# A change to a kernel

A Trainium2 kernel in raw Bass. Each change is traced through the code before it is run; then its result is given, and at the end why.

## The inputs

From the reference program:

~~~python
kernel_name = 'mk_seq_preln_d1_jaxref_r8_e4fd31'
_drawn_inputs = setup_inputs
def setup_inputs(seed: int=0):
    np.random.seed(seed)
    _w = jnp.asarray
    def _L0_attn_setup():
        import jax, jax.numpy as jnp
        import numpy as np
        HIDDEN = 256
        NUM_HEADS = 16
        HEAD_DIM = 128
        WINDOW = 128
        ROPE_THETA = 10000.0
        B, L = (1, 512)
        def _apply_rotary(x, cos, sin):
            d2 = x.shape[-1] // 2
            x1, x2 = (x[..., :d2], x[..., d2:])
            return jnp.concatenate([x1 * cos - x2 * sin, x2 * cos + x1 * sin], axis=-1)
        key = jax.random.key(seed)
        k0, k1, k2, k3, k4 = jax.random.split(key, 5)
        s = 1.0 / np.sqrt(HIDDEN)
        return {'hidden_states': jax.random.normal(k0, (B, L, HIDDEN), dtype=jnp.float32), 'wq': jax.random.normal(k1, (HIDDEN, NUM_HEADS * HEAD_DIM), dtype=jnp.float32) * s, 'wk': jax.random.normal(k2, (HIDDEN, NUM_HEADS * HEAD_DIM), dtype=jnp.float32) * s, 'wv': jax.random.normal(k3, (HIDDEN, NUM_HEADS * HEAD_DIM), dtype=jnp.float32) * s, 'wo': jax.random.normal(k4, (NUM_HEADS * HEAD_DIM, HIDDEN), dtype=jnp.float32) * s}
    _L0_attn_in = _L0_attn_setup()
    def _L0_ffn_setup():
        import jax, jax.numpy as jnp
        import numpy as np
        EPS = 1e-08
        def _bit_quant(w):
            scale = jnp.maximum(jnp.mean(jnp.abs(w)), EPS)
            w_ternary = jnp.clip(jnp.round(w / scale), -1.0, 1.0)
            return w + jax.lax.stop_gradient(w_ternary - w)
        key = jax.random.key(seed)
        k = jax.random.split(key, 5)
        emb, dff = (256, 1024)
        B, S = (4, 256)
        x = jax.random.normal(k[0], (B, S, emb), dtype=jnp.float32)
        w1 = jax.random.normal(k[1], (dff, emb), dtype=jnp.float32) * 0.02
        b1 = jax.random.normal(k[2], (dff,), dtype=jnp.float32) * 0.02
        w2 = jax.random.normal(k[3], (emb, dff), dtype=jnp.float32) * 0.02
        b2 = jax.random.normal(k[4], (emb,), dtype=jnp.float32) * 0.02
        return {'x': x, 'w1': w1, 'b1': b1, 'w2': w2, 'b2': b2}
    _L0_ffn_in = _L0_ffn_setup()
    _d = {'L0_attn_hidden_states': _L0_attn_in['hidden_states'], 'L0_attn_wq': _L0_attn_in['wq'], 'L0_attn_wk': _L0_attn_in['wk'], 'L0_attn_wv': _L0_attn_in['wv'], 'L0_attn_wo': _L0_attn_in['wo'], 'L0_ffn_w1': _L0_ffn_in['w1'], 'L0_ffn_b1': _L0_ffn_in['b1'], 'L0_ffn_w2': _L0_ffn_in['w2'], 'L0_ffn_b2': _L0_ffn_in['b2']}
    _x0 = _d['L0_attn_hidden_states']
    _d['L0_attn_hidden_states'] = jax.random.normal(jax.random.fold_in(jax.random.key(seed), 1), (1, 1024, 256), dtype=_x0.dtype)
    del _x0
    return _d
def setup_inputs(seed=0):
    import zlib
    import numpy as np
    out = dict(_drawn_inputs(seed))
    spreads = {}
    factors = {'L0_ffn_b1': 42.62, 'L0_ffn_b2': 64.0}
    for name, (base, spread) in spreads.items():
        noise = np.random.default_rng([zlib.crc32(name.encode()), seed]).standard_normal(out[name].shape)
        drawn = base * np.exp(spread * noise) if base else spread * noise
        out[name] = jnp.asarray(drawn.astype(out[name].dtype))
    for name, factor in factors.items():
        out[name] = (out[name] * factor).astype(out[name].dtype)
    return out
~~~

## The kernel

This version passes the check below. Parts that the changes do not touch are left out, as marked.

~~~python
from contextlib import ExitStack
import concourse.bass as bass
from concourse import mybir
P = 128
ALU = mybir.AluOpType
ACT = mybir.ActivationFunctionType
AX = mybir.AxisListType
F32 = mybir.dt.float32
F32R = mybir.dt.float32r
BIG = 3.4028234663852886e38
def preln_block_kernel(nc, x, wq, wk, wv, wo, w1t, b1, w2t, b2, cos_t, sin_t, in_prev, mask_t, ident, out):
    T, D = x.shape
    HD = P
    HEADS = wq.shape[1] // HD
    PAIRS = HEADS // 2
    NT = T // P
    KD = D // P
    F = w1t.shape[1]
    NF = F // P
    HALF = T // 2
    SCALE = float(HD) ** -0.5
    EPS_LN = 1e-5
    EPS_Q = 1e-8
    NW = D * F
    CHUNKS = 4 * HEADS
    LAST = 8 * PAIRS - 1
    assert T == 1024 and D == 256 and F == 1024
    with ExitStack() as ctx:
        def sb(name, shape, dt=F32):
            return ctx.enter_context(nc.sbuf_tensor(name, shape, dt))
        def bank(name):
            return ctx.enter_context(nc.psum_tensor(name, [P, 512], F32))
        def sem(name):
            return ctx.enter_context(nc.semaphore(name))
        xres = sb("xres", [P, NT, D])
# ... lines 36 to 53 left out
        nothing = sb("nothing", [P, P])
        ident_sb = sb("ident_sb", [P, P])
        probs = [sb(f"probs{i}", [P, 2, P]) for i in range(2)]
# ... lines 57 to 59 left out
        rinv = sb("rinv", [P, 2, 2])
        probsT = sb("probsT", [P, 2, 2, P])
        v_sb = sb("v_sb", [P, NT, 2 * HD])
        gT_hi = sb("gT_hi", [P, NF, T], F32R)
        gT_lo = sb("gT_lo", [P, NF, T], F32R)
        def rot_hi(a, w):
            return gT_hi[:, 2 * a + w]
        def rot_lo(a, w):
            return gT_lo[:, 2 * a + w]
        def oT_hi(a):
            return gT_hi[:, 4 + a]
        def oT_lo(a):
            return gT_lo[:, 4 + a]
        w1_raw = sb("w1_raw", [P, KD * F])
# ... lines 74 to 82 left out
        minus_half = sb("minus_half", [P, NT])
        mean_ones = sb("mean_ones", [P, P])
        abs_sum = sb("abs_sum", [P, 2, 4])
        mean_abs = sb("mean_abs", [P, 2])
        thr = sb("thr", [P, 2, 2])
        gelu_tmp = turn
        final = xnorm
        PR = [bank(f"PR{i}") for i in range(2)]
        SC = [bank(f"SC{i}") for i in range(2)]
        PT = bank("PT")
        OT = bank("OT")
        VB = bank("VB")
        WB = bank("WB")
        x_in = [sem(f"x_in{i}") for i in range(4)]
        tab_in = sem("tab_in")
        mask_in = sem("mask_in")
        ident_in = sem("ident_in")
        bias_in = sem("bias_in")
        w12_in = [sem(f"w{k + 1}_in") for k in range(2)]
# ... lines 102 to 133 left out
        rinv_done = sem("rinv_done")
        scaled = sem("scaled")
        pt_done = sem("pt_done")
        pt_masked = sem("pt_masked")
        pv_done = sem("pv_done")
        othi_done = sem("othi_done")
        otlo_done = sem("otlo_done")
        v_done = sem("v_done")
        v_copied = sem("v_copied")
        wo_done = sem("wo_done")
        wo_added = sem("wo_added")
# ... lines 145 to 159 left out
        def half_of(c):
            return slice((c // 2) * HALF, (c // 2 + 1) * HALF)
        def before(s, d=1):
            return ((s - d) % 8) // 4, (s - d) % 4
        def glo_count(k):
            return k // 4 + 1 if k % 4 == 3 else k - k // 4 + 1
        block = ctx.enter_context(nc.Block())
        @block.sync
        def _(sp):
            xv = x.rearrange("(t p) d -> p t d", p=P)
            ov = out.rearrange("(t p) d -> p t d", p=P)
            def load_head(head, a):
                for w, src in ((0, wq), (1, wk)):
                    s = src.rearrange("(k p) n -> p k n", p=P)
                    sp.dma_start(qk_raw[a][:, w], s[:, :, bass.ds(head * HD, HD)]).then_inc(qk_in[a], 16)
            def load_v(pair):
                s = wv.rearrange("(k p) n -> p k n", p=P)
                sp.dma_start(v_raw[:], s[:, :, bass.ds(pair * 2 * HD, 2 * HD)]).then_inc(v_in, 16)
            def load_o(pair):
                s = wo[bass.ds(pair * 2 * HD, 2 * HD), :].rearrange("(a p) n -> p a n", p=P)
                sp.dma_start(o_raw[:], s).then_inc(o_in, 16)
            def swap(m, c):
                sp.wait_ge(proj_copied, m + 1)
                for to, fr in ((0, HD // 2), (HD // 2, 0)):
                    sp.dma_start(swapped[c][to:to + HD // 2, :],
                                 turn[c][fr:fr + HD // 2, :]).then_inc(swap_in[c], 16)
            def pair_steps(pair, ahead):
                for s in range(8):
                    if not (ahead == 0 and s >= 4):
                        swap(8 * pair + s + 4, s % 4)
                    if s == 2 and ahead == 2:
                        sp.wait_ge(qklo_done, 2 * pair + 3)
                        load_head(2 * pair + 4, 0)
                    if s == 6 and ahead == 2:
                        sp.wait_ge(qklo_done, 2 * pair + 4)
                        load_head(2 * pair + 5, 1)
                    if s == 4 and ahead == 2:
                        sp.wait_ge(vlo_done, pair + 2)
                        load_v(pair + 2)
                    if s == 7 and ahead >= 1:
                        sp.wait_ge(olo_done, pair + 1)
                        load_o(pair + 1)
            for i in range(4):
                sp.dma_start(xres[:, 2 * i:2 * i + 2], xv[:, 2 * i:2 * i + 2]).then_inc(x_in[i], 16)
                if i == 0:
                    sp.dma_start(ident_sb[:], ident).then_inc(ident_in, 16)
# ... lines 206 to 228 left out
            sp.dma_start(b1_sb[:], b1).then_inc(bias_in, 16)
            sp.dma_start(b2_sb[:], b2.rearrange("(a d) -> a d", a=1).broadcast_to([P, D])).then_inc(bias_in, 16)
            pair_steps(0, 2)
            with sp.Fori(1, PAIRS - 2) as pair:
# ... lines 233 to 240 left out
        def _(pe):
            mm = nc.tensor.matmul
            def transpose_x(ln, half):
                banks = (SC, PR)[ln]
                for kd in range(KD):
                    if half == 1:
                        pe.wait_ge(xt_lo_done, ln * 4 + kd + 1)
                    if kd == 0:
                        pe.wait_ge(xn_ready, ln * NT + half * 4 + 4)
                    for t in range(4):
                        last = nc.tensor.transpose(banks[kd][:, t * P:(t + 1) * P],
                                                   xnorm[:, half * 4 + t, kd * P:(kd + 1) * P], ident_sb[:])
                    last.then_inc(xt_ready, 1)
            def project(head, a, c, m):
                if c == 0:
                    pe.wait_ge(qklo_done, head + 1)
                if not (isinstance(m, int) and m < 2):
                    pe.wait_ge(proj_copied, m - 1)
                n = 0
                for kd in range(KD):
                    for wt, xt in ((qk_lo[a], xT_hi), (qk_hi[a], xT_lo), (qk_hi[a], xT_hi)):
                        last = mm(PR[c % 2][:], wt[:, c % 2, kd], xt[:, kd, half_of(c)],
                                  start=(n == 0), stop=(n == 3 * KD - 1))
                        n += 1
                last.then_inc(proj_done, 1)
            def project_v(pair, c, v):
                if c == 0:
                    pe.wait_ge(vlo_done, pair + 1)
                if not (isinstance(v, int) and v == 0):
                    pe.wait_ge(v_copied, v)
                if isinstance(v, int) and v == 4:
                    pe.wait_ge(mean_read, 2)
                for i in range(2):
                    t = 2 * c + i
                    n = 0
                    for kd in range(KD):
                        for xt, wt in ((xT_hi, v_lo), (xT_lo, v_hi), (xT_hi, v_hi)):
                            last = mm(VB[:, i * 256:(i + 1) * 256], xt[:, kd, t * P:(t + 1) * P], wt[:, kd],
                                      start=(n == 0), stop=(n == 3 * KD - 1))
                            n += 1
                last.then_inc(v_done, 1)
            def scores(n, head, a, j):
                if j == 0:
                    pe.wait_ge(rotlo_done, 4 * head + 2)
                if j == 2:
                    pe.wait_ge(rotlo_done, 4 * head + 4)
                if not (isinstance(n, int) and n < 2):
                    pe.wait_ge(exp_done, 2 * n - 2)
                for i in range(2):
                    t = 2 * j + i
                    k0 = max(t - 1, 0)
                    o0 = i * 256 + (k0 - t + 1) * P
                    terms = ((rot_lo(a, 0), rot_hi(a, 1)), (rot_hi(a, 0), rot_lo(a, 1)), (rot_hi(a, 0), rot_hi(a, 1)))
                    for p_, (q, k) in enumerate(terms):
                        last = mm(SC[j % 2][:, o0:(i + 1) * 256], q[:, t * P:(t + 1) * P], k[:, k0 * P:(t + 1) * P],
                                  start=(p_ == 0), stop=(p_ == 2))
                last.then_inc(scores_done, 1)
            def transpose_probs(n, j):
                pe.wait_ge(scaled, n + 1)
                if not (isinstance(n, int) and n == 0):
                    pe.wait_ge(pt_masked, n)
                for i in range(2):
                    last = nc.tensor.transpose(PT[:, i * P:(i + 1) * P], probs[j % 2][:, i], ident_sb[:])
                last.then_inc(pt_done, 1)
            def weigh_v(n, pair, a, j):
                pe.wait_ge(pt_masked, n + 1)
                pe.wait_ge(v_copied, 4 * pair + j + 1)
                if not (isinstance(n, int) and n == 0):
                    pe.wait_ge(otlo_done, n)
                for i in range(2):
                    t = 2 * j + i
                    b0 = 1 if t == 0 else 0
                    for b in range(b0, 2):
                        last = mm(OT[:, i * P:(i + 1) * P], v_sb[:, t - 1 + b, a * HD:(a + 1) * HD],
                                  probsT[:, i, b], start=(b == b0), stop=(b == 1))
                last.then_inc(pv_done, 1)
            def project_out(pair, c, w):
                if c == 0:
                    pe.wait_ge(olo_done, pair + 1)
                pe.wait_ge(otlo_done, 8 * pair + 5 + c)
                if not (isinstance(w, int) and w == 0):
                    pe.wait_ge(wo_added, w)
                for i in range(2):
                    t = 2 * c + i
                    n = 0
                    for a in range(2):
                        for ot, wt in ((oT_hi(a), o_lo), (oT_lo(a), o_hi), (oT_hi(a), o_hi)):
                            last = mm(WB[:, i * 256:(i + 1) * 256], ot[:, t * P:(t + 1) * P], wt[:, a],
                                      start=(n == 0), stop=(n == 5))
                            n += 1
                last.then_inc(wo_done, 1)
            def means_of_abs():
                pe.wait_ge(abs_done, 2)
                pe.wait_ge(v_copied, 4)
                mm(VB[:, 0:8], mean_ones[:], abs_sum[:].rearrange("p k i -> p (k i)"),
                   start=True, stop=True).then_inc(mean_done, 1)
            def pair_steps(pair, first, last):
                for s in range(8):
                    n = 8 * pair + s
                    a, j = s // 4, s % 4
                    pa, pj = before(s)
                    scores(n, 2 * pair + a, a, j)
                    if not (first and s == 0):
                        transpose_probs(n - 1, pj)
                    if not (last and s >= 4):
                        project(2 * pair + a + 1, 1 - a, j, n + 4)
                    if not (first and s == 0):
                        weigh_v(n - 1, pair if s > 0 else pair - 1, pa, pj)
                    if s < 2:
                        project_v(pair, 2 + s, 4 * pair + 2 + s)
                    if s >= 6 and not last:
                        project_v(pair + 1, s - 6, 4 * pair + s - 2)
                    if s < 4 and not first:
                        project_out(pair - 1, s, 4 * pair - 4 + s)
                    if s == 4 and first:
                        means_of_abs()
                    if s >= 6 and last:
                        project_out(pair, s - 6, 4 * pair + s - 6)
            pe.wait_ge(ident_in, 16)
            transpose_x(0, 0)
            pe.wait_ge(xt_lo_done, 2)
            project(0, 0, 0, 0)
            project(0, 0, 1, 1)
            transpose_x(0, 1)
            project_v(0, 0, 0)
            project_v(0, 1, 1)
            pe.wait_ge(xt_lo_done, 4)
            project(0, 0, 2, 2)
            project(0, 0, 3, 3)
            pair_steps(0, True, False)
            with pe.Fori(1, PAIRS - 1) as pair:
                pair_steps(pair, False, False)
            pair_steps(PAIRS - 1, False, True)
            transpose_probs(LAST, 3)
            project_out(PAIRS - 1, 2, 4 * PAIRS - 2)
            transpose_x(1, 0)
            weigh_v(LAST, PAIRS - 1, 1, 3)
            project_out(PAIRS - 1, 3, 4 * PAIRS - 1)
            hb = [SC[0], SC[1], PT, VB]
            pe.wait_ge(tern_done, 2)
            for half in range(2):
                pe.wait_ge(xt_lo_done, 4 + 2 * half + 2)
                for f in range(NF):
                    k = half * NF + f
                    if k >= 4:
                        pe.wait_ge(gelu_done, k - 3)
                    for kd in range(KD):
                        for p_, xt in enumerate((xT_lo, xT_hi)):
                            last = mm(hb[k % 4][:], w1_sb[:, kd, f * P:(f + 1) * P],
                                      xt[:, kd, half * HALF:(half + 1) * HALF],
                                      start=(kd == 0 and p_ == 0), stop=(kd == KD - 1 and p_ == 1))
                    last.then_inc(h_done, 1)
                    if k == 1:
                        transpose_x(1, 1)
            yb = [OT, WB, PR[0], PR[1]]
            for c in range(NT // 2):
                pe.wait_ge(glo_done[0], (c // 2 + 1) * (NF - NF // 4))
                pe.wait_ge(glo_done[1], (c // 2 + 1) * (NF // 4))
                for i in range(2):
                    t = 2 * c + i
                    for f in range(NF):
                        for p_, gt in enumerate((gT_lo, gT_hi)):
                            last = mm(yb[c][:, i * 256:(i + 1) * 256], gt[:, f, t * P:(t + 1) * P], w2_sb[:, f],
                                      start=(f == 0 and p_ == 0), stop=(f == NF - 1 and p_ == 1))
                last.then_inc(y_done, 1)
        @block.scalar
        def _(act):
            copy = nc.scalar.copy
            def xt_hi(ln, half):
                banks = (SC, PR)[ln]
                for kd in range(KD):
                    act.wait_ge(xt_ready, ln * 4 + half * 2 + kd + 1)
                    copy(xT_hi[:, kd, half * HALF:(half + 1) * HALF], banks[kd][:]).then_inc(xt_hi_done, 1)
            def qkhi(a, loads, head, reused):
                act.wait_ge(qk_in[a], 32 * loads)
                if reused:
                    act.wait_ge(proj_done, 4 * (head - 1))
                copy(qk_hi[a][:], qk_raw[a][:]).then_inc(qkhi_done, 1)
            def vhi(pair, reused):
                act.wait_ge(v_in, 16 * (pair + 1))
                if reused:
                    act.wait_ge(v_done, 4 * pair)
                copy(v_hi[:], v_raw[:]).then_inc(vhi_done, 1)
            def ohi(pair, reused):
                act.wait_ge(o_in, 16 * (pair + 1))
                if reused:
                    act.wait_ge(wo_done, 4 * pair)
                copy(o_hi[:], o_raw[:]).then_inc(ohi_done, 1)
            def copy_proj(c, m):
                act.wait_ge(proj_done, m + 1)
                if not (isinstance(m, int) and m < 4):
                    act.wait_ge(rotlo_done, m - 3)
                copy(turn[c][:], PR[c % 2][:]).then_inc(proj_copied, 1)
            def rothi(a, c, m):
                act.wait_ge(rot_done, m + 1)
                copy(rot_hi(a, c % 2)[:, half_of(c)], turn[c][:]).then_inc(rothi_done, 1)
            def exps(n, j):
                act.wait_ge(negmax_done, n + 1)
                for i in range(2):
                    nc.scalar.activation(probs[j % 2][:, i], SC[j % 2][:, i * 256 + P:(i + 1) * 256], ACT.Exp,
                                         bias=negmax[:, j % 2, i:i + 1], scale=SCALE,
                                         accum_out=rowsum[:, j % 2, i:i + 1]).then_inc(exp_done, 1)
            def copy_v(c, v):
                act.wait_ge(v_done, v + 1)
                copy(v_sb[:, 2 * c:2 * c + 2], VB[:].rearrange("p (t n) -> p t n", t=2)).then_inc(v_copied, 1)
            def ot_hi(n, a, j):
                act.wait_ge(pv_done, n + 1)
                copy(oT_hi(a)[:, 2 * j * P:(2 * j + 2) * P], OT[:, 0:256]).then_inc(othi_done, 1)
            def abs_sums(k):
                act.wait_ge(w12_in[k], 16)
                raw = (w1_raw, w2_raw)[k]
                dest = (w1_sb, w2_sb)[k][:].rearrange("p a b -> p (a b)")
                for i in range(4):
                    cs = slice(i * NW // P // 4, (i + 1) * NW // P // 4)
                    last = nc.scalar.activation(dest[:, cs], raw[:, cs], ACT.Abs, accum_out=abs_sum[:, k, i:i + 1])
                last.then_inc(abs_done, 1)
            def pair_steps(pair, first, last):
                for s in range(8):
                    n = 8 * pair + s
                    m = n + 4
                    a, j = s // 4, s % 4
                    if not (last and s >= 6):
                        a2, c2 = before(s + 4, 2)
                        rothi(a2, c2, m - 2)
                    exps(n, j)
                    if not (last and s >= 4):
                        copy_proj(j, m)
                    if not (first and s == 0):
                        ot_hi(n - 1, *before(s))
                    if s < 2:
                        copy_v(2 + s, 4 * pair + 2 + s)
                    if s >= 6 and not last:
                        copy_v(s - 6, 4 * pair + s - 2)
                    if s == 1 and not last:
                        qkhi(0, pair + 2, 2 * pair + 2, True)
                    if s == 5 and not last:
                        qkhi(1, pair + 2, 2 * pair + 3, True)
                    if s == 3 and not last:
                        vhi(pair + 1, True)
                    if s == (4 if last else 6):
                        ohi(pair, not first)
                    if s in (2, 3) and first:
                        abs_sums(s - 2)
            nc.scalar.preload_act_table(ACT.Exp)
            qkhi(0, 1, 0, False)
            xt_hi(0, 0)
            vhi(0, False)
            copy_proj(0, 0)
            copy_proj(1, 1)
            xt_hi(0, 1)
            qkhi(1, 1, 1, False)
            copy_v(0, 0)
            copy_v(1, 1)
            copy_proj(2, 2)
            rothi(0, 0, 0)
            copy_proj(3, 3)
            rothi(0, 1, 1)
            pair_steps(0, True, False)
            with act.Fori(1, PAIRS - 1) as pair:
                pair_steps(pair, False, False)
            pair_steps(PAIRS - 1, False, True)
            xt_hi(1, 0)
            ot_hi(LAST, 1, 3)
            nc.scalar.preload_act_table(ACT.Gelu)
            act.wait_ge(bias_in, 32)
            hb = [SC[0], SC[1], PT, VB]
            for k in range(2 * NF):
                f = k % NF
                act.wait_ge(h_done, k + 1)
                if k >= 4:
                    act.wait_ge(glo_done[1 if k % 4 == 3 else 0], glo_count(k - 4))
                nc.scalar.activation(gelu_tmp[k % 4][:], hb[k % 4][:], ACT.Gelu,
                                     bias=b1_sb[:, f:f + 1]).then_inc(gelu_done, 1)
                if k == 2:
                    xt_hi(1, 1)
        @block.vector
        def _(dve):
            tt = nc.vector.tensor_tensor
            def norm_stats(ln, half):
                hs = slice(half * 4, half * 4 + 4)
                for t in range(half * 4, half * 4 + 4):
                    if ln == 0 and t % 2 == 0:
                        dve.wait_ge(x_in[t // 2], 16)
                    if ln == 1 and t % 2 == 0:
                        dve.wait_ge(wo_added, 4 * PAIRS - 3 + t // 2)
                    nc.vector.bn_stats(stats[:, t], xres[:, t]).then_inc(bn_done, 1)
                for t in range(half * 4, half * 4 + 4):
                    dve.wait_ge(bn_done, ln * NT + t + 1)
                    nc.vector.bn_aggr(mv[:, t], stats[:, t]).then_inc(aggr_done, 1)
                dve.wait_ge(aggr_done, ln * NT + half * 4 + 4)
                nc.vector.tensor_scalar(var_eps[:, hs], mv[:, hs, 1], EPS_LN, None, ALU.add).then_inc(var_ready, 1)
            def normalise(ln, half):
                dve.wait_ge(rstd_ready, 2 * ln + half + 1)
                for t in range(half * 4, half * 4 + 4):
                    nc.vector.tensor_scalar(xnorm[:, t], xres[:, t], mv[:, t, 0:1], rstd[:, t:t + 1],
                                            ALU.subtract, ALU.mult).then_inc(xn_ready, 1)
            def xt_lo(ln, half):
                banks = (SC, PR)[ln]
                hs = slice(half * HALF, (half + 1) * HALF)
                for kd in range(KD):
                    dve.wait_ge(xt_hi_done, ln * 4 + half * 2 + kd + 1)
                    tt(xT_lo[:, kd, hs], banks[kd][:], xT_hi[:, kd, hs].bitcast(F32),
                       ALU.subtract).then_inc(xt_lo_done, 1)
            def times_cos(c, m, swaps):
                dve.wait_ge(swap_in[c], 32 * swaps)
                tt(turn[c][:], turn[c][:], cos_sb[:, half_of(c)], ALU.mult).then_inc(cos_done, 1)
            def rotlo(a, c, m):
                dve.wait_ge(rothi_done, m + 1)
                tt(rot_lo(a, c % 2)[:, half_of(c)], turn[c][:], rot_hi(a, c % 2)[:, half_of(c)].bitcast(F32),
                   ALU.subtract).then_inc(rotlo_done, 1)
            def merge(n, j, first_in_loop):
                if first_in_loop:
                    dve.wait_ge(scores_done, n + 1)
                    nc.vector.memset(rowsum[:, j % 2], 0.0)
                else:
                    dve.wait_ge(mask_in, 32)
                    dve.wait_ge(scores_done, n + 1)
                sc = SC[j % 2][:].rearrange("p (i b k) -> p i b k", i=2, b=2)
                if j == 0:
                    nc.vector.copy_predicated(sc[:, 0, 1], in_prev_sb[:], nothing[:])
                    nc.vector.copy_predicated(sc[:, 1, 1], in_prev_sb[:], sc[:, 1, 0]).then_inc(merged, 1)
                else:
                    nc.vector.copy_predicated(sc[:, :, 1], in_prev_sb[:].unsqueeze(1).broadcast_to([P, 2, P]),
                                              sc[:, :, 0]).then_inc(merged, 1)
                dve.wait_ge(merged, n + 1)
                nc.vector.tensor_reduce(rowmax[:, j % 2], sc[:, :, 1], AX.X, ALU.max).then_inc(max_done, 1)
                dve.wait_ge(max_done, n + 1)
                nc.vector.tensor_scalar(negmax[:, j % 2], rowmax[:, j % 2], -SCALE, None,
                                        ALU.mult).then_inc(negmax_done, 1)
            def scale_probs(n, j):
                dve.wait_ge(exp_done, 2 * n + 2)
                nc.vector.reciprocal(rinv[:, j % 2], rowsum[:, j % 2]).then_inc(rinv_done, 1)
                dve.wait_ge(rinv_done, n + 1)
                for i in range(2):
                    last = nc.vector.tensor_scalar(probs[j % 2][:, i], probs[j % 2][:, i],
                                                   rinv[:, j % 2, i:i + 1], None, ALU.mult)
                last.then_inc(scaled, 1)
            def mask_pt(n):
                dve.wait_ge(pt_done, n + 1)
                if not (isinstance(n, int) and n == 0):
                    dve.wait_ge(pv_done, n)
                tt(probsT[:], PT[:, 0:256].rearrange("p (i q) -> p i q", i=2).unsqueeze(2).broadcast_to([P, 2, 2, P]),
                   mask_sb[:].unsqueeze(1).broadcast_to([P, 2, 2, P]), ALU.mult).then_inc(pt_masked, 1)
            def ot_lo(n, a, j):
                dve.wait_ge(othi_done, n + 1)
                ts = slice(2 * j * P, (2 * j + 2) * P)
                tt(oT_lo(a)[:, ts], OT[:, 0:256], oT_hi(a)[:, ts].bitcast(F32), ALU.subtract).then_inc(otlo_done, 1)
            def add_out(c, w):
                dve.wait_ge(wo_done, w + 1)
                ts = slice(2 * c, 2 * c + 2)
                tt(xres[:, ts], WB[:].rearrange("p (t d) -> p t d", t=2), xres[:, ts], ALU.add).then_inc(wo_added, 1)
            def thresholds():
                dve.wait_ge(mean_done, 1)
                for k in range(2):
                    nc.vector.tensor_reduce(mean_abs[:, k:k + 1], VB[:, 4 * k:4 * k + 4], AX.X,
                                            ALU.add).then_inc(mean_read, 1)
                dve.wait_ge(mean_read, 2)
                nc.vector.tensor_scalar(thr[:, :, 0], mean_abs[:], EPS_Q, 0.5, ALU.max, ALU.mult)
                nc.vector.tensor_scalar(thr[:, :, 1], mean_abs[:], EPS_Q, -0.5, ALU.max, ALU.mult).then_inc(thr_done, 1)
            def pair_steps(pair, first, last):
                for s in range(8):
                    n = 8 * pair + s
                    m = n + 4
                    j = s % 4
                    merge(n, j, s < 2 and not isinstance(n, int))
                    if not (first and s == 0):
                        mask_pt(n - 1)
                    if not (last and s >= 6):
                        rotlo(*before(s + 4, 2), m - 2)
                    scale_probs(n, j)
                    if not (last and s >= 5):
                        c1 = (s - 1) % 4
                        times_cos(c1, m - 1, 2 * pair + (s + 3) // 4 + 1)
                    if not (first and s == 0):
                        ot_lo(n - 1, *before(s))
                    if s < 4 and not first:
                        add_out(s, 4 * pair - 4 + s)
                    if s == 5 and first:
                        thresholds()
                    if s >= 6 and last:
                        add_out(s - 6, 4 * pair + s - 6)
            nc.vector.memset(mean_ones[:], 1.0 / NW)
            nc.vector.memset(minus_half[:], -0.5).then_inc(consts_set, 1)
            norm_stats(0, 0)
            normalise(0, 0)
            norm_stats(0, 1)
            xt_lo(0, 0)
            normalise(0, 1)
            xt_lo(0, 1)
            dve.wait_ge(tab_in, 32)
            times_cos(0, 0, 1)
            times_cos(1, 1, 1)
            rotlo(0, 0, 0)
            times_cos(2, 2, 1)
            rotlo(0, 1, 1)
            dve.wait_ge(nothing_set, 1)
            dve.wait_ge(mask_in, 32)
            pair_steps(0, True, False)
            with dve.Fori(1, PAIRS - 1) as pair:
                pair_steps(pair, False, False)
            pair_steps(PAIRS - 1, False, True)
            norm_stats(1, 0)
            mask_pt(LAST)
            normalise(1, 0)
            add_out(2, 4 * PAIRS - 2)
            ot_lo(LAST, 1, 3)
            xt_lo(1, 0)
            add_out(3, 4 * PAIRS - 1)
            norm_stats(1, 1)
            normalise(1, 1)
            def ghi(k):
                hs = slice((k // NF) * HALF, (k // NF + 1) * HALF)
                dve.wait_ge(gelu_done, k + 1)
                nc.vector.tensor_copy(gT_hi[:, k % NF, hs], gelu_tmp[k % 4][:]).then_inc(ghi_done, 1)
            def glo(k):
                hs = slice((k // NF) * HALF, (k // NF + 1) * HALF)
                dve.wait_ge(ghi_done, k + 1)
                tt(gT_lo[:, k % NF, hs], gelu_tmp[k % 4][:], gT_hi[:, k % NF, hs].bitcast(F32),
                   ALU.subtract).then_inc(glo_done[0], 1)
            ghi(0)
            for k in range(2 * NF):
                if k + 1 < 2 * NF:
                    ghi(k + 1)
                if k % 4 != 3:
                    glo(k)
                if k == 1:
                    xt_lo(1, 1)
            yb = [OT, WB, PR[0], PR[1]]
            dve.wait_ge(b2_added, NT)
            for c in range(NT // 2):
                dve.wait_ge(y_done, c + 1)
                tt(final[:, 2 * c:2 * c + 2], yb[c][:].rearrange("p (t d) -> p t d", t=2), xres[:, 2 * c:2 * c + 2],
                   ALU.add).then_inc(fin_done, 1)
        @block.gpsimd
        def _(pool):
            tt = nc.gpsimd.tensor_tensor
            def rsqrt(ln, half):
                hs = slice(half * 4, half * 4 + 4)
                pool.wait_ge(var_ready, 2 * ln + half + 1)
                tt(rstd[:, hs], var_eps[:, hs], minus_half[:, hs], ALU.pow).then_inc(rstd_ready, 1)
            def qklo(a, head):
                pool.wait_ge(qkhi_done, head + 1)
                tt(qk_lo[a][:], qk_raw[a][:], qk_hi[a][:].bitcast(F32), ALU.subtract).then_inc(qklo_done, 1)
            def vlo(pair):
                pool.wait_ge(vhi_done, pair + 1)
                tt(v_lo[:], v_raw[:], v_hi[:].bitcast(F32), ALU.subtract).then_inc(vlo_done, 1)
            def olo(pair):
                pool.wait_ge(ohi_done, pair + 1)
                tt(o_lo[:], o_raw[:], o_hi[:].bitcast(F32), ALU.subtract).then_inc(olo_done, 1)
            def rotate(c, m, swaps):
                pool.wait_ge(swap_in[c], 32 * swaps)
                tt(swapped[c][:], swapped[c][:], sin_sb[:, half_of(c)], ALU.mult).then_inc(sin_done, 1)
                pool.wait_ge(cos_done, m + 1)
                pool.wait_ge(sin_done, m + 1)
                tt(turn[c][:], turn[c][:], swapped[c][:], ALU.add).then_inc(rot_done, 1)
            def ternary(part):
                k, part = part // 3, part % 3
                raw = (w1_raw, w2_raw)[k]
                dest = (w1_sb, w2_sb)[k][:].rearrange("p a b -> p (a b)")
                if part == 0:
                    pool.wait_ge(thr_done, 1)
                    nc.gpsimd.tensor_scalar(dest, raw[:], thr[:, k, 1:2], None, ALU.is_lt).then_inc(below_done, 1)
                if part == 1:
                    nc.gpsimd.tensor_scalar(raw[:], raw[:], thr[:, k, 0:1], None, ALU.is_gt).then_inc(above_done, 1)
                if part == 2:
                    pool.wait_ge(below_done, k + 1)
                    pool.wait_ge(above_done, k + 1)
                    tt(dest, raw[:], dest.bitcast(F32), ALU.subtract).then_inc(tern_done, 1)
            def pair_steps(pair, first, last):
                for s in range(8):
                    m = 8 * pair + s + 4
                    if not (last and s >= 5):
                        rotate((s - 1) % 4, m - 1, 2 * pair + (s + 3) // 4 + 1)
                    if s == 1 and not last:
                        qklo(0, 2 * pair + 2)
                    if s == 5 and not last:
                        qklo(1, 2 * pair + 3)
                    if s == 3 and not last:
                        vlo(pair + 1)
                    if s == (4 if last else 6):
                        olo(pair)
                    if last and s < 6:
                        ternary(s)
# ... lines 724 to 741 left out
            for k in range(2 * NF):
                hs = slice((k // NF) * HALF, (k // NF + 1) * HALF)
                if k % 4 == 3:
                    pool.wait_ge(ghi_done, k + 1)
                    tt(gT_lo[:, k % NF, hs], gelu_tmp[k % 4][:], gT_hi[:, k % NF, hs].bitcast(F32),
                       ALU.subtract).then_inc(glo_done[1], 1)
                if k < NT:
                    pool.wait_ge(xn_ready, NT + k + 1)
                    tt(xres[:, k], xres[:, k], b2_sb[:], ALU.add).then_inc(b2_added, 1)
def tables(T, HD):
    import numpy as np
    inv_freq = (np.float32(1.0) / np.power(np.float32(10000.0), np.arange(0, HD, 2, dtype=np.float32) / np.float32(HD))).astype(np.float32)
    freqs = np.arange(T, dtype=np.float32)[:, None] * inv_freq[None, :]
    c, s = np.cos(freqs).astype(np.float32).T, np.sin(freqs).astype(np.float32).T
    q = np.arange(HD)[:, None]
    k = np.arange(HD)[None, :]
    prev = k > q
    mask_t = np.concatenate([prev.T, ~prev.T], 1)
    return {"cos_t": np.concatenate([c, c], 0), "sin_t": np.concatenate([-s, s], 0),
            "in_prev": prev.astype(np.int32), "mask_t": mask_t.astype(np.float32), "ident": np.eye(HD, dtype=np.float32)}
def kernel(L0_attn_hidden_states, L0_attn_wq, L0_attn_wk, L0_attn_wv, L0_attn_wo, L0_ffn_w1, L0_ffn_b1, L0_ffn_w2,
# ... lines 763 to 772 left out
    args = {k: nc.dram_tensor(f"in_{k}", v.shape, mybir.dt.from_np(v.dtype), kind="ExternalInput").ap()
            for k, v in arrays.items()}
    out = nc.dram_tensor("out_y", x[0].shape, F32, kind="ExternalOutput").ap()
# ... lines 776 to 779 left out
~~~

## The check

Each version is built for the chip and then run in the instruction-level simulator with its race detector on. The run must end, and the outputs must be finite and agree with the reference within bounds. A version can fail by a data race, a semaphore race, a deadlock, NaN or inf, wrong values, a read of memory that it has not written, or a refusal by the build. The simulator fills memory that was never written with NaN and refuses most reads of bytes that still belong to an earlier tile.

## Change 1, to the kernel above

~~~diff
--- before.py
+++ after.py
@@ -89,9 +89,10 @@
         final = xnorm
         PR = [bank(f"PR{i}") for i in range(2)]
         SC = [bank(f"SC{i}") for i in range(2)]
-        PT = bank("PT")
-        OT = bank("OT")
-        VB = bank("VB")
+        PO = bank("PO")
+        PT = PO[:, 0:256]
+        OT = PO[:, 256:512]
+        VB = [bank(f"VB{i}") for i in range(2)]
         WB = bank("WB")
         x_in = [sem(f"x_in{i}") for i in range(4)]
         tab_in = sem("tab_in")
@@ -266,8 +267,8 @@
             def project_v(pair, c, v):
                 if c == 0:
                     pe.wait_ge(vlo_done, pair + 1)
-                if not (isinstance(v, int) and v == 0):
-                    pe.wait_ge(v_copied, v)
+                if not (isinstance(v, int) and v < 2):
+                    pe.wait_ge(v_copied, v - 1)
                 if isinstance(v, int) and v == 4:
                     pe.wait_ge(mean_read, 2)
                 for i in range(2):
@@ -275,7 +276,7 @@
                     n = 0
                     for kd in range(KD):
                         for xt, wt in ((xT_hi, v_lo), (xT_lo, v_hi), (xT_hi, v_hi)):
-                            last = mm(VB[:, i * 256:(i + 1) * 256], xt[:, kd, t * P:(t + 1) * P], wt[:, kd],
+                            last = mm(VB[c % 2][:, i * 256:(i + 1) * 256], xt[:, kd, t * P:(t + 1) * P], wt[:, kd],
                                       start=(n == 0), stop=(n == 3 * KD - 1))
                             n += 1
                 last.then_inc(v_done, 1)
@@ -331,31 +332,31 @@
                 last.then_inc(wo_done, 1)
             def means_of_abs():
                 pe.wait_ge(abs_done, 2)
-                pe.wait_ge(v_copied, 4)
-                mm(VB[:, 0:8], mean_ones[:], abs_sum[:].rearrange("p k i -> p (k i)"),
+                pe.wait_ge(v_copied, 3)
+                mm(VB[0][:, 0:8], mean_ones[:], abs_sum[:].rearrange("p k i -> p (k i)"),
                    start=True, stop=True).then_inc(mean_done, 1)
             def pair_steps(pair, first, last):
                 for s in range(8):
                     n = 8 * pair + s
                     a, j = s // 4, s % 4
                     pa, pj = before(s)
-                    scores(n, 2 * pair + a, a, j)
                     if not (first and s == 0):
                         transpose_probs(n - 1, pj)
+                    scores(n, 2 * pair + a, a, j)
+                    if 1 <= s <= 4 and not first:
+                        project_out(pair - 1, s - 1, 4 * pair - 5 + s)
+                    if s == 0:
+                        project_v(pair, 3, 4 * pair + 3)
+                    if s >= 5 and not last:
+                        project_v(pair + 1, s - 5, 4 * pair + s - 1)
                     if not (last and s >= 4):
                         project(2 * pair + a + 1, 1 - a, j, n + 4)
                     if not (first and s == 0):
                         weigh_v(n - 1, pair if s > 0 else pair - 1, pa, pj)
-                    if s < 2:
-                        project_v(pair, 2 + s, 4 * pair + 2 + s)
-                    if s >= 6 and not last:
-                        project_v(pair + 1, s - 6, 4 * pair + s - 2)
-                    if s < 4 and not first:
-                        project_out(pair - 1, s, 4 * pair - 4 + s)
                     if s == 4 and first:
                         means_of_abs()
-                    if s >= 6 and last:
-                        project_out(pair, s - 6, 4 * pair + s - 6)
+                    if s == 7 and last:
+                        project_out(pair, 0, 4 * pair)
             pe.wait_ge(ident_in, 16)
             transpose_x(0, 0)
             pe.wait_ge(xt_lo_done, 2)
@@ -365,6 +366,7 @@
             project_v(0, 0, 0)
             project_v(0, 1, 1)
             pe.wait_ge(xt_lo_done, 4)
+            project_v(0, 2, 2)
             project(0, 0, 2, 2)
             project(0, 0, 3, 3)
             pair_steps(0, True, False)
@@ -372,11 +374,12 @@
                 pair_steps(pair, False, False)
             pair_steps(PAIRS - 1, False, True)
             transpose_probs(LAST, 3)
+            project_out(PAIRS - 1, 1, 4 * PAIRS - 3)
+            weigh_v(LAST, PAIRS - 1, 1, 3)
             project_out(PAIRS - 1, 2, 4 * PAIRS - 2)
             transpose_x(1, 0)
-            weigh_v(LAST, PAIRS - 1, 1, 3)
             project_out(PAIRS - 1, 3, 4 * PAIRS - 1)
-            hb = [SC[0], SC[1], PT, VB]
+            hb = [SC[0], SC[1], VB[0], VB[1]]
             pe.wait_ge(tern_done, 2)
             for half in range(2):
                 pe.wait_ge(xt_lo_done, 4 + 2 * half + 2)
@@ -392,7 +395,7 @@
                     last.then_inc(h_done, 1)
                     if k == 1:
                         transpose_x(1, 1)
-            yb = [OT, WB, PR[0], PR[1]]
+            yb = [PO, WB, PR[0], PR[1]]
             for c in range(NT // 2):
                 pe.wait_ge(glo_done[0], (c // 2 + 1) * (NF - NF // 4))
                 pe.wait_ge(glo_done[1], (c // 2 + 1) * (NF // 4))
@@ -440,12 +443,18 @@
                     nc.scalar.activation(probs[j % 2][:, i], SC[j % 2][:, i * 256 + P:(i + 1) * 256], ACT.Exp,
                                          bias=negmax[:, j % 2, i:i + 1], scale=SCALE,
                                          accum_out=rowsum[:, j % 2, i:i + 1]).then_inc(exp_done, 1)
+            def scale_probs(n, j):
+                act.wait_ge(rinv_done, n + 1)
+                for i in range(2):
+                    last = nc.scalar.activation(probs[j % 2][:, i], probs[j % 2][:, i], ACT.Copy,
+                                                scale=rinv[:, j % 2, i:i + 1])
+                last.then_inc(scaled, 1)
             def copy_v(c, v):
                 act.wait_ge(v_done, v + 1)
-                copy(v_sb[:, 2 * c:2 * c + 2], VB[:].rearrange("p (t n) -> p t n", t=2)).then_inc(v_copied, 1)
+                copy(v_sb[:, 2 * c:2 * c + 2], VB[c % 2][:].rearrange("p (t n) -> p t n", t=2)).then_inc(v_copied, 1)
             def ot_hi(n, a, j):
                 act.wait_ge(pv_done, n + 1)
-                copy(oT_hi(a)[:, 2 * j * P:(2 * j + 2) * P], OT[:, 0:256]).then_inc(othi_done, 1)
+                copy(oT_hi(a)[:, 2 * j * P:(2 * j + 2) * P], OT).then_inc(othi_done, 1)
             def abs_sums(k):
                 act.wait_ge(w12_in[k], 16)
                 raw = (w1_raw, w2_raw)[k]
@@ -465,10 +474,13 @@
                     exps(n, j)
                     if not (last and s >= 4):
                         copy_proj(j, m)
+                    scale_probs(n, j)
                     if not (first and s == 0):
                         ot_hi(n - 1, *before(s))
-                    if s < 2:
-                        copy_v(2 + s, 4 * pair + 2 + s)
+                    if s == 0 and not first:
+                        copy_v(2, 4 * pair + 2)
+                    if s == 1:
+                        copy_v(3, 4 * pair + 3)
                     if s >= 6 and not last:
                         copy_v(s - 6, 4 * pair + s - 2)
                     if s == 1 and not last:
@@ -491,6 +503,7 @@
             qkhi(1, 1, 1, False)
             copy_v(0, 0)
             copy_v(1, 1)
+            copy_v(2, 2)
             copy_proj(2, 2)
             rothi(0, 0, 0)
             copy_proj(3, 3)
@@ -503,7 +516,7 @@
             ot_hi(LAST, 1, 3)
             nc.scalar.preload_act_table(ACT.Gelu)
             act.wait_ge(bias_in, 32)
-            hb = [SC[0], SC[1], PT, VB]
+            hb = [SC[0], SC[1], VB[0], VB[1]]
             for k in range(2 * NF):
                 f = k % NF
                 act.wait_ge(h_done, k + 1)
@@ -567,24 +580,19 @@
                 dve.wait_ge(max_done, n + 1)
                 nc.vector.tensor_scalar(negmax[:, j % 2], rowmax[:, j % 2], -SCALE, None,
                                         ALU.mult).then_inc(negmax_done, 1)
-            def scale_probs(n, j):
+            def inverse_sum(n, j):
                 dve.wait_ge(exp_done, 2 * n + 2)
                 nc.vector.reciprocal(rinv[:, j % 2], rowsum[:, j % 2]).then_inc(rinv_done, 1)
-                dve.wait_ge(rinv_done, n + 1)
-                for i in range(2):
-                    last = nc.vector.tensor_scalar(probs[j % 2][:, i], probs[j % 2][:, i],
-                                                   rinv[:, j % 2, i:i + 1], None, ALU.mult)
-                last.then_inc(scaled, 1)
             def mask_pt(n):
                 dve.wait_ge(pt_done, n + 1)
                 if not (isinstance(n, int) and n == 0):
                     dve.wait_ge(pv_done, n)
-                tt(probsT[:], PT[:, 0:256].rearrange("p (i q) -> p i q", i=2).unsqueeze(2).broadcast_to([P, 2, 2, P]),
+                tt(probsT[:], PT.rearrange("p (i q) -> p i q", i=2).unsqueeze(2).broadcast_to([P, 2, 2, P]),
                    mask_sb[:].unsqueeze(1).broadcast_to([P, 2, 2, P]), ALU.mult).then_inc(pt_masked, 1)
             def ot_lo(n, a, j):
                 dve.wait_ge(othi_done, n + 1)
                 ts = slice(2 * j * P, (2 * j + 2) * P)
-                tt(oT_lo(a)[:, ts], OT[:, 0:256], oT_hi(a)[:, ts].bitcast(F32), ALU.subtract).then_inc(otlo_done, 1)
+                tt(oT_lo(a)[:, ts], OT, oT_hi(a)[:, ts].bitcast(F32), ALU.subtract).then_inc(otlo_done, 1)
             def add_out(c, w):
                 dve.wait_ge(wo_done, w + 1)
                 ts = slice(2 * c, 2 * c + 2)
@@ -592,7 +600,7 @@
             def thresholds():
                 dve.wait_ge(mean_done, 1)
                 for k in range(2):
-                    nc.vector.tensor_reduce(mean_abs[:, k:k + 1], VB[:, 4 * k:4 * k + 4], AX.X,
+                    nc.vector.tensor_reduce(mean_abs[:, k:k + 1], VB[0][:, 4 * k:4 * k + 4], AX.X,
                                             ALU.add).then_inc(mean_read, 1)
                 dve.wait_ge(mean_read, 2)
                 nc.vector.tensor_scalar(thr[:, :, 0], mean_abs[:], EPS_Q, 0.5, ALU.max, ALU.mult)
@@ -602,23 +610,23 @@
                     n = 8 * pair + s
                     m = n + 4
                     j = s % 4
-                    merge(n, j, s < 2 and not isinstance(n, int))
                     if not (first and s == 0):
                         mask_pt(n - 1)
+                    merge(n, j, s < 2 and not isinstance(n, int))
                     if not (last and s >= 6):
                         rotlo(*before(s + 4, 2), m - 2)
-                    scale_probs(n, j)
+                    inverse_sum(n, j)
                     if not (last and s >= 5):
                         c1 = (s - 1) % 4
                         times_cos(c1, m - 1, 2 * pair + (s + 3) // 4 + 1)
                     if not (first and s == 0):
                         ot_lo(n - 1, *before(s))
-                    if s < 4 and not first:
-                        add_out(s, 4 * pair - 4 + s)
+                    if 1 <= s <= 4 and not first:
+                        add_out(s - 1, 4 * pair - 5 + s)
                     if s == 5 and first:
                         thresholds()
-                    if s >= 6 and last:
-                        add_out(s - 6, 4 * pair + s - 6)
+                    if s == 7 and last:
+                        add_out(0, 4 * pair)
             nc.vector.memset(mean_ones[:], 1.0 / NW)
             nc.vector.memset(minus_half[:], -0.5).then_inc(consts_set, 1)
             norm_stats(0, 0)
@@ -639,11 +647,12 @@
             with dve.Fori(1, PAIRS - 1) as pair:
                 pair_steps(pair, False, False)
             pair_steps(PAIRS - 1, False, True)
+            mask_pt(LAST)
+            add_out(1, 4 * PAIRS - 3)
             norm_stats(1, 0)
-            mask_pt(LAST)
             normalise(1, 0)
+            ot_lo(LAST, 1, 3)
             add_out(2, 4 * PAIRS - 2)
-            ot_lo(LAST, 1, 3)
             xt_lo(1, 0)
             add_out(3, 4 * PAIRS - 1)
             norm_stats(1, 1)
@@ -665,7 +674,7 @@
                     glo(k)
                 if k == 1:
                     xt_lo(1, 1)
-            yb = [OT, WB, PR[0], PR[1]]
+            yb = [PO, WB, PR[0], PR[1]]
             dve.wait_ge(b2_added, NT)
             for c in range(NT // 2):
                 dve.wait_ge(y_done, c + 1)
~~~

### Trace

1. The hunks, in order.
 - Banks: `PT` and `OT` become the halves `PO[:, 0:256]` and `PO[:, 256:512]` of one bank. `VB` becomes two banks. The count is PR 2, SC 2, PO 1, VB 2, WB 1 = 8.
 - `project_v`: it writes `VB[c % 2]`, and the reuse wait becomes `v_copied >= v - 1`.
 - `means_of_abs`: uses `VB[0]` and waits for `v_copied >= 3`.
 - PE `pair_steps`: transpose first, then scores, `project_out`, `project_v`, `project`, `weigh_v`. `project_v(pair + 1, ...)` starts at s = 5, and `project_out` moves to s = 1..4.
 - PE prologue and tail: `project_v(0, 2, 2)` is added, and the tail is reordered. `hb` uses `VB[0]`, `VB[1]`; `yb` uses `PO`.
 - ACT: a new `scale_probs` uses `rinv` and increments `scaled`. `copy_v` and `ot_hi` take the new operands, with new steps for `copy_v`.
 - DVE: `inverse_sum` keeps only the reciprocal. `mask_pt` precedes `merge`, `add_out` moves one step later, and `thresholds` reads `VB[0]`. The tail is reordered.

2. Space and legality. Eight full PSUM banks fit. The ScalarE copy takes a per-partition SBUF scale and writes SBUF fp32, which the engine can do. `rinv` has shape [P, 2, 2], and `rinv[:, j % 2, i:i + 1]` is one value per partition, written by `nc.vector.reciprocal` before `rinv_done`. `act.wait_ge(rinv_done, n + 1)` covers that read, which closes it.

3. Do the two VB banks have correct reuse? In the prologue, v = 0 and 1 need no wait, and v = 2 waits for `v_copied >= 1`, the copy of v = 0 out of `VB[0]`. At pair 0, s = 0, v = 3 waits for 2, the copy of v = 1. In a middle pair, `project_v(pair + 1, 0, 4 * pair + 4)` at s = 5 waits for `4 * pair + 3`, which covers the previous c = 2 copy at s = 0. The s = 7 call, c = 2, writes `VB[0]` after the c = 0 copy. The last producer, c = 3 at the next s = 0, waits for the c = 1 copy. The counts close.

4. Does `copy_v` overwrite V blocks still needed? At s = 6, `copy_v(0, ...)` follows `ot_hi(n - 1, ...)` on ACT, with n - 1 = 8p + 5. That waits for `pv_done >= 8p + 6`, so the last read of blocks 0 and 1 is complete. At s = 7 and the following s = 0 the same pairing covers blocks 2, 3 and then 4, 5. At s = 1 the copy into blocks 6, 7 follows the weighting of the earlier pair's LAST-type step. This closes.

5. Does the later `project_out` lose `oT` to the next pair? At s = 1, `project_out(pair - 1, 0, ...)` reads columns 0:256. Those columns are rewritten by `ot_hi(8 * pair, ...)`, which waits for `weigh_v(8 * pair, ...)`, later in the same PE step. The Trainium skill's TensorE page states that matmuls start and complete in program order, so the reads come first. The same holds through s = 4 for c = 3.

6. Do PT and OT in one bank stay apart? At first-pair step 2, `transpose_probs(1, ...)` waits for `scaled >= 2` and `pt_masked >= 1`. On ACT at step 1, `scale_probs(1, 1)` precedes `ot_hi(0, ...)`. Thus `scaled` can reach 2 while `ot_hi` still has its read of `OT` ahead. On PE, `weigh_v(0, ...)` is immediately before `transpose_probs(1, ...)`, and neither transpose wait names `othi_done` or `otlo_done`.

7. The columns are disjoint, so no bytes are lost by address. The Trainium skill's PSUM page says collisions go by bank × quadrant even at disjoint columns. PE writing columns 0:256 and ACT reading 256:512 on all partitions are therefore an unordered bank conflict. Whether the check reports one at disjoint columns depends on its granularity. The suspicion stays open as a real conflict.

8. Can the first pair get past the threshold work? At s = 4, `means_of_abs()` waits for `abs_done >= 2` and `v_copied >= 3`. ACT runs the `abs_sums` at s = 2 and 3, and copies v = 0, 1, 2 in the prologue. `mean_done` reaches 1.

9. First pair, s = 5, n = 5 on PE: `transpose_probs(4, 0)`, `scores(5, ...)`, then `project_v(1, 0, 4)`, since `s >= 5 and not last` gives v = 4·0 + 5 - 1 = 4. It is a Python int, so `if isinstance(v, int) and v == 4: pe.wait_ge(mean_read, 2)` is emitted. `project(...)` and `weigh_v(4, ...)` lie behind it in the PE queue.

10. Who raises `mean_read`? Only the two reductions in `thresholds()`. On DVE at s = 5 the order is `mask_pt(4)`, `merge(5, ...)`, `rotlo`, `inverse_sum`, `times_cos`, `ot_lo(4, ...)`, then `thresholds()`. `ot_lo(4, ...)` waits for `othi_done >= 5`.

11. Can `othi_done` reach 5? It is raised by `ot_hi(4, ...)`, which waits for `pv_done >= 5`. The fifth `pv_done` increment is on `weigh_v(4, ...)`, number 0 being the first. That call is behind the PE wait of step 9. ACT is also held earlier: at s = 5 `copy_proj(1, 9)` waits for `proj_done >= 10`, and that `project` is behind the same PE wait.

12. Does any other route break the cycle? `mean_read` stands at 0. PE needs `mean_read` 2, DVE needs `othi_done` 5, and ACT needs `proj_done` 10 and then `pv_done` 5. Before the change, `project_v(pair + 1, 0, ...)` was issued at s = 6, after `weigh_v` of step 5, so `thresholds()` could run. No printed line supplies another increment. The cycle exists for every timing.

13. Weighing. The cycle PE → DVE → ACT → PE at pair 0, s = 5 is certain on every schedule and does not depend on how bank accesses are judged. The unordered PT/OT use at step 2 comes earlier in the program and is the main rival, but at disjoint columns its report depends on the detector's granularity. The forecast is that the run stops with PE waiting for `mean_read >= 2`.

Verdict before the run: it deadlocks (chance of passing: 2 in 100).

### Result

The version failed with a data race.

~~~text
PsumBankConflict: PSUM bank conflict (core 0): PE WRITE(PO) and the earlier Activation READ(PO) both use PSUM bank 4, partitions 0-31, and nothing orders them: the earlier instruction is Activation instruction #29 and engine PE is only synchronized with Activation instructions through #28.
Prior Instruction I-1642 : ACT TensorCopy wait:S[pv_done]>=1 out=[dt.float32r@gT_hi_set+4096:[[8192, 128], [1, 256]]] in=[dt.float32@PO_set+256:[[512, 128], [1, 256]]]  update:S[othi_done]++1
Current Instruction I-406 :  PE Matmult wait:S[pt_masked]>=1 out=[dt.float32@PO_set:[[512, 128], [1, 128]]] in=[dt.float32@ident_sb_set:[[128, 128], [1, 128]], dt.float32@probs1_set:[[256, 128], [1, 128]]] start_tensor_calc=True stop_tensor_calc=True is_transpose=True tile_size=(128, 128) tile_position=(0, 0) 
~~~

## Trying a fix

Steps 6 and 7 found it: `I-406` is `transpose_probs(1, 1)`, `I-1642` is `ot_hi(0, ...)`, both in `PO`. Each transpose must wait for `otlo_done >= n`, which also covers `othi_done`. Steps 9 to 12 hold too, so `thresholds()` must precede DVE's step 5.

~~~diff
--- before.py
+++ after.py
@@ -301,4 +301,5 @@
                 if not (isinstance(n, int) and n == 0):
                     pe.wait_ge(pt_masked, n)
+                    pe.wait_ge(otlo_done, n)
                 for i in range(2):
                     last = nc.tensor.transpose(PT[:, i * P:(i + 1) * P], probs[j % 2][:, i], ident_sb[:])
@@ -624,5 +625,5 @@
                     if 1 <= s <= 4 and not first:
                         add_out(s - 1, 4 * pair - 5 + s)
-                    if s == 5 and first:
+                    if s == 4 and first:
                         thresholds()
                     if s == 7 and last:
~~~

`ot_lo(n - 1)` follows `ot_hi(n - 1)`, so `otlo_done >= n` orders both reads before `transpose_probs(n, ...)` and keeps `mask_pt(n)` off ACT's read. It sits one step earlier on DVE, behind a `weigh_v` already issued, so no cycle appears. At step 4 `thresholds()` needs only `means_of_abs()`, also at step 4, and releases v = 4. The V, WB and tail counts close on recount; a conflict in a left-out line is the remaining risk. Chance of passing: 88 in 100.

The patched version passed the check.

The run confirms that the two hunks together end the conflict and leave no deadlock; neither was tested alone, and the patched version was not run on a chip. The patch cures. It gives up the overlap of a transpose with the previous `OT` reads, and makes the same wait in `weigh_v` redundant. "must precede DVE's step 5" is false: `thresholds()` before `ot_lo(4, ...)` within step 5 would also break the cycle.

## Why change 1 failed

The rule, on the Trainium skill's PSUM page, is that engines conflict by bank and quadrant; disjoint columns do not help. Before the change `PT` and `OT` had separate banks, so a transpose needed no wait on the readers of `OT`.

The second fault has its own rule: a wait must not stand in a queue ahead of work that its own increment needs. Before the change `weigh_v(4, ...)` stood ahead of the `mean_read` wait.

A chip could be harmed. The page reports `PSUM_COLLISION` for a TensorE write beside a ScalarE read at disjoint columns, with mostly wrong read data when they overlap. Nothing orders these two in the failing version; whether they overlap in time on a chip is not run.

The trace in hindsight. Steps 6 and 7 reached the right pair, but step 7 left it open: "Whether the check reports one at disjoint columns depends on its granularity." Step 13 then placed it below the deadlock. The check's text names a data race and exempts no disjoint columns, though it does not mention bank conflicts; the page cited in step 7 gives the granularity as bank × quadrant. The missing order follows from the waits, so it holds whatever the timing. It also occurs at pair 0, s = 2, before the s = 5 wait that step 9 relies on. Both facts were printed.

The cycle of steps 9 to 12 holds on a recount, but no run reached it, because the conflict stopped the simulation first. The patched version does not have it: `if s == 4 and first:` puts `thresholds()` behind `ot_lo(3, ...)`, whose `weigh_v(3, ...)` PE issues before `means_of_abs()`.

To carry over. When two PSUM buffers used by different engines are merged into one bank, treat their columns as one resource on each 32-partition quadrant that both use: for each access to one half, read or write, find what orders it against every other engine's accesses to the other half. A semaphore raised by an instruction that precedes such an access on its own engine does not show that the access is done.
